# Constant-row factors fetched four trios at a time into idle aggregate space, then placed by the Scalar engine

A Trainium2 kernel in raw Bass, reviewed for correctness before it was run.

## The reference

~~~python
import numpy as np
import jax
import jax.numpy as jnp
def _softmax(x, axis=-1):
    return jax.nn.softmax(x, axis=axis)
def _gelu(x):
    return jax.nn.gelu(x, approximate=True)
def _silu(x):
    return jax.nn.silu(x)
def _sigmoid(x):
    return jax.nn.sigmoid(x)
def _layernorm(x, axis=-1, eps=1e-05):
    m = jnp.mean(x, axis=axis, keepdims=True)
    v = jnp.var(x, axis=axis, keepdims=True)
    return (x - m) / jnp.sqrt(v + eps)
def _scatter_add(tgt, idx, src, axis=0):
    return tgt.at[idx].add(src)
def _segment_sum(src, seg, n):
    return jax.ops.segment_sum(src, seg, n)
kernel_name = 'mk_gnn_resnorm_d1_gnn_r32_89f8e5'
def setup_inputs(seed: int=0):
    np.random.seed(seed)
    _w = jnp.asarray
    def _rec_inputs():
        import jax
        import jax.numpy as jnp
        _gk = jax.random.key(seed)
        x = -0.0002117 + 1 * jax.random.normal(jax.random.fold_in(_gk, 1), (10000, 512), jnp.float32)
        src = jax.random.randint(jax.random.fold_in(_gk, 2), (10000,), 0, 10000, jnp.int32)
        dst = jnp.minimum((10000 * jax.random.uniform(jax.random.fold_in(_gk, 3), (10000,)) ** 2.0).astype(jnp.int32), 9999)
        _o = jnp.argsort(dst, stable=True)
        src = src[_o]
        dst = dst[_o]
        return (x, src, dst)
    x, src, dst = _rec_inputs()
    def _L0_gnn_setup():
        import jax, jax.numpy as jnp
        import numpy as np
        from functools import partial
        N_NODES = 50000
        N_EDGES = 5000
        D = 512
        N_LAYERS = 8
        LN_EPS = 1e-05
        def _layer_norm(x, g, b):
            mu = jnp.mean(x, axis=-1, keepdims=True)
            var = jnp.mean(jnp.square(x - mu), axis=-1, keepdims=True)
            return (x - mu) * jax.lax.rsqrt(var + LN_EPS) * g + b
        key = jax.random.key(seed)
        ks = jax.random.split(key, 4)
        features = jax.random.normal(ks[0], (N_NODES, D), dtype=jnp.float32)
        src = jax.random.randint(ks[1], (N_EDGES,), 0, N_NODES, dtype=jnp.int64)
        dst = jax.random.randint(ks[2], (N_EDGES,), 0, N_NODES, dtype=jnp.int64)
        Ws = jax.random.normal(ks[3], (N_LAYERS, D, D), dtype=jnp.float32) * (1.0 / np.sqrt(D))
        bs = jnp.zeros((N_LAYERS, D), dtype=jnp.float32)
        ln_g = jnp.ones((N_LAYERS, D), dtype=jnp.float32)
        ln_b = jnp.zeros((N_LAYERS, D), dtype=jnp.float32)
        return {'features': features, 'src': src, 'dst': dst, 'Ws': Ws, 'bs': bs, 'ln_g': ln_g, 'ln_b': ln_b}
    _L0_gnn_all = _L0_gnn_setup()
    _L0_gnn_in = {k: v for k, v in _L0_gnn_all.items() if k in ('Ws', 'bs', 'ln_g', 'ln_b')}
    del _L0_gnn_all
    return {'x': x, 'src': src, 'dst': dst, 'L0_gnn_Ws': _L0_gnn_in['Ws'], 'L0_gnn_bs': _L0_gnn_in['bs'], 'L0_gnn_ln_g': _L0_gnn_in['ln_g'], 'L0_gnn_ln_b': _L0_gnn_in['ln_b']}
def reference(x, src, dst, L0_gnn_Ws, L0_gnn_bs, L0_gnn_ln_g, L0_gnn_ln_b):
    import jax
    import jax.numpy as jnp
    def _L0_gnn_ref(features, src, dst, Ws, bs, ln_g, ln_b):
        import jax, jax.numpy as jnp
        import numpy as np
        from functools import partial
        N_NODES = 50000
        N_EDGES = 5000
        D = 512
        N_LAYERS = 8
        LN_EPS = 1e-05
        def _layer_norm(x, g, b):
            mu = jnp.mean(x, axis=-1, keepdims=True)
            var = jnp.mean(jnp.square(x - mu), axis=-1, keepdims=True)
            return (x - mu) * jax.lax.rsqrt(var + LN_EPS) * g + b
        n = features.shape[0]
        ones_e = jnp.ones(src.shape[0], dtype=features.dtype)
        deg_out = jnp.clip(jax.ops.segment_sum(ones_e, src, num_segments=n), 1.0)
        deg_in = jnp.clip(jax.ops.segment_sum(ones_e, dst, num_segments=n), 1.0)
        norm_out = jax.lax.rsqrt(deg_out)[:, None]
        norm_in = jax.lax.rsqrt(deg_in)[:, None]
        def layer(h, params):
            W, b, g, beta = params
            h = h * norm_out
            agg = jax.ops.segment_sum(h[src], dst, num_segments=n)
            agg = agg * norm_in
            out = agg @ W + b
            out = _layer_norm(out, g, beta)
            out = jax.nn.gelu(out, approximate=False)
            return (out, None)
        h, _ = jax.lax.scan(layer, features, (Ws, bs, ln_g, ln_b))
        return h
    x = _layernorm(x + _L0_gnn_ref(x, src, dst, L0_gnn_Ws, L0_gnn_bs, L0_gnn_ln_g, L0_gnn_ln_b), axis=-1)
    return x
_drawn_inputs = setup_inputs
def setup_inputs(seed=0):
    import zlib
    import numpy as np
    out = dict(_drawn_inputs(seed))
    spreads = {'L0_gnn_bs': (0.0, 0.1), 'L0_gnn_ln_g': (1.0, 0.2), 'L0_gnn_ln_b': (0.0, 0.1)}
    factors = {}
    for name, (base, spread) in spreads.items():
        noise = np.random.default_rng([zlib.crc32(name.encode()), seed]).standard_normal(out[name].shape)
        drawn = base * np.exp(spread * noise) if base else spread * noise
        out[name] = jnp.asarray(drawn.astype(out[name].dtype))
    for name, factor in factors.items():
        out[name] = (out[name] * factor).astype(out[name].dtype)
    return out
~~~

## The kernel before

This version passed the check below.

Parts that the change does not touch are left out, as marked.

~~~python
import concourse.bass as bass
from concourse import mybir
from contextlib import ExitStack
N = 10000
E = 10000
D = 512
LAYERS = 8
EPS = 1e-5
P = 128
KB = D // P
ET = P - 1
NE = 80
NR = 80
PADDED = NR * P
GS = 5
SC = 8
RUN = 32
RUNS = 3
CR = RUN * P
UN = 2 * GS
AHEAD = 3
FS = 8
LATE = 4
COLS = 8
LEVELS = 3
SETS = LEVELS + 2
NC = 2 * SETS
SLACK = 768
ROWS = PADDED + 1024
NT = NE + UN
TRIO = 3
ITS_MIN, PAIRS_MIN, TRIOS_MIN = 1, 3, 2
BRIDGE = 9
PRIME = 8
CT = 8
CE = CT * P
CH = NE // CT
HT = 16
G = 4
LOOKUPS = LEVELS + 4
REAL = LEVELS
KEPT = {0: 0, 1: 1, 2: 2, 4: 3, 5: 4, 6: 5}
BY_SRC = (REAL, LEVELS + 2, LEVELS + 3)
VALUE_NO = (1, 2, 3, 1, 4, 5, 6)
LC = LAYERS - 1
FAC_STEPS = 8
KINDS = 5
FLY = 8
ROOT_AT = 4
f32, f32r, i32, bf16 = mybir.dt.float32, mybir.dt.float32r, mybir.dt.int32, mybir.dt.bfloat16
ALU = mybir.AluOpType
ACT = mybir.ActivationFunctionType
def done(n):
    return n + PRIME
def straight(q):
    return q < (LEVELS + 1) * CH or q % 3 == 2
def turns(q):
    return range(4 * q // 3, 4 * (q + 1) // 3)
def copied(q):
    return sum(not straight(i) for i in range(q))
def copy_no(a):
    return [q for q in range(LOOKUPS * CH) if not straight(q)][a]
def build(nc, x, src, dst, dst_prev, dst_row, Ws, bs, ln_g, ln_b, out):
    hbufs = [nc.dram_tensor(f"h_rows{i}", (ROWS, D), f32).ap() for i in range(2)]
    rank_d = nc.dram_tensor("node_rows", (P, NR), i32).ap()
    coef_d = nc.dram_tensor("row_factors", (KINDS, LC, SLACK + RUNS * CR), f32).ap()
    vec_d = nc.dram_tensor("row_vectors", (LAYERS, 2 * KINDS, D), f32).ap()
    abc_d = nc.dram_tensor("variance_terms", (LC, 3), f32).ap()
    outs_d = nc.dram_tensor("out_degrees", (PADDED, COLS), f32).ap()
    ctx = ExitStack()
    with ctx:
        def sb(n, s, d=f32):
            return ctx.enter_context(nc.sbuf_tensor(n, s, d))
        def sem(n):
            return ctx.enter_context(nc.semaphore(n))
        agg_t = sb("agg_t", [P, KB, PADDED])
        with nc.sbuf_tensor("dst_low_digits", [P, (NE - HT) // G, P, G], bf16) as kept_digits:
            dst_lo_a = kept_digits
# ... lines 79 to 83 left out
        with nc.sbuf_tensor("rows", [P, UN, D], f32) as gathered:
# ... lines 85 to 92 left out
        with nc.sbuf_tensor("sel", [P, GS, P], f32) as selections:
# ... lines 94 to 113 left out
        ps_g = ctx.enter_context(nc.psum_tensor("ps_a", [P, GS, KB, P], f32))
        ps_a = [ps_g[:, i, :, :] for i in range(GS)]
        ps_y = [ctx.enter_context(nc.psum_tensor(f"ps_y{i}", [P, D], f32)) for i in range(2)]
        ps_z = ctx.enter_context(nc.psum_tensor("ps_z", [P, D], f32))
# ... lines 118 to 252 left out
        GX = 4
# ... lines 254 to 293 left out
        fh_ok = sem("row_factors_high_made")
        fl_ok = sem("row_factors_low_made")
        vh_ok = sem("row_vectors_high_made")
        vl_ok = sem("row_vectors_low_made")
        fac_st = sem("row_factors_stored")
        fac_all = sem("row_factors_landed")
        fill_st = sem("row_factors_filled")
        co_in = sem("constant_factors_in")
        co_pe = sem("constant_products_done")
        co_h = sem("constant_gelu_done")
        co_st = [sem(f"constant_rows_stored{k}") for k in range(TRIO)]
        co_tick = sem("constant_ticks")
        hot_ok = sem("one_hots_made")
        hist_ok = sem("histograms_done")
        turn_ok = sem("one_hots_turned")
        turned = sem("turned_one_hots_kept")
        val_ok = sem("lookup_values_ready")
        lk_ok = sem("lookup_rows_out")
        lk_ev = sem("lookup_rows_copied")
# ... lines 313 to 381 left out
        block = ctx.enter_context(nc.Block())
        def within(value, low, high):
            return nc.s_assert_within(value, low, high,
                                      skip_runtime_bounds_check_because="ranks and counts of N nodes and E edges bound it")
        def layer_counts(eng, L, earlier=None):
            word = eng.value_load(lay_t[0:1, L:L + 1], min_val=0, max_val=(1 << 21) - 1)
            pairs = within(word & 255, 0, NR // 2 - PAIRS_MIN) + PAIRS_MIN
# ... lines 389 to 396 left out
            for value in counts[3:] if L > 1 else ():
                eng.compute_val(value)
            return counts
        def place(eng, n, most):
            return eng.value_load(at_t[0:1, n:n + 1], min_val=SLACK if n in (2, 3) else 0, max_val=most)
        def tile_at(first, group, size):
            return within(first + group * size, 0, NT - size)
        def column(eng, t, first_row):
            row = eng.value_load(q0[0:1, bass.ds(t, 1)])
            return within(row - first_row, 0, PADDED - P)
        def trio_row(rb, g):
            return within(rb - (g + 1) * (TRIO * P), 0, SLACK + PADDED - TRIO * P)
        def both(factors):
            return factors.bitcast(f32r).unsqueeze(0).to_broadcast([2, KINDS, TRIO * P])
        FULL = N // P
        TAIL = N - FULL * P
        QUADS = NR // GX
        TILES = [(t, P if t < FULL else TAIL) for t in range(FULL + 1)]
        ENDS = [1, 2, 4] + list(range(GX + GX, FULL - 2, GX)) + [FULL - 2, FULL + 1]
        GROUPS = list(zip([0] + ENDS[:-1], ENDS))
        def places(g):
            first = GROUPS[g][0] % (2 * FS)
            return slice(first, first + GROUPS[g][1] - GROUPS[g][0])
        @block.sync
        def _(sp):
            sp.dma_start(dst_i, dst).then_inc(h_st[1], 16)
            sp.dma_start(src_i, src).then_inc(h_st[0], 16)
            sp.dma_start(prev_i, dst_prev).then_inc(prev_in, 16)
            sp.dma_start(w_raw[0:2, 1, :], bs[0, :].partition_broadcast(2)).then_inc(b_in, 16)
            for tile, table in ((p_b, bs), (p_g, ln_g), (p_z, ln_b)):
                sp.dma_start(tile, table[0:LC, :]).then_inc(prm_in, 16)
            for n in range(4):
                sp.dma_start(w_ring[n], Ws[1, n * P:(n + 1) * P, :]).then_inc(uw_in[n], 16)
            sp.wait_ge(rows_clear, 1)
            sp.wait_ge(v_step, 10)
            for n in range(2):
                sp.dma_start(coef_d[n * 3:n * 3 + 2, :, 0:SLACK].rearrange("a l (b n) -> (a l) b n", b=2),
                             b_rows[32:32 + 2 * LC, 0:SLACK // 2].bitcast(f32).unsqueeze(1).to_broadcast([2 * LC, 2, SLACK // 2]))\
                  .then_inc(fill_st, 16)
            sp.dma_start(coef_d[2, :, :].rearrange("l (p n) -> p l n", n=P),
                         ones_w[0:(SLACK + RUNS * CR) // P, :].bitcast(f32).unsqueeze(1).to_broadcast([(SLACK + RUNS * CR) // P, LC, P]))\
              .then_inc(fill_st, 16)
            def clear(h):
                sp.dma_start(h.rearrange("(a p) n -> p a n", p=P),
                             zero_row.unsqueeze(1).to_broadcast([P, ROWS // P, D])).then_inc(h_clear, 16)
            clear(hbufs[0])
            sp.wait_ge(sc_ok, LEVELS * CH)
            sp.wait_ge(sturned, 4 * CH)
            sp.dma_start(l_b, bs[1:LAYERS, :]).then_inc(lb_in, 16)
            sp.dma_start(l_g, ln_g[1:LAYERS, :]).then_inc(lb_in, 16)
            sp.dma_start(l_v[:, 2, :], ln_b[1:LAYERS, :]).then_inc(lb_in, 16)
            for n in range(4, KB * LC):
                sp.wait_ge(u_mm, n - 3)
                sp.dma_start(w_ring[n % 4], Ws[1 + n // KB, n % KB * P:(n % KB + 1) * P, :]).then_inc(uw_in[n % 4], 16)
            sp.wait_ge(rank_ok, 1)
            sp.dma_start(rank_d, idx_f).then_inc(rank_st, 16)
            sp.wait_ge(u_mm, KB * LC)
            for n in range(KB):
                sp.dma_start(w_ring[n], Ws[0, n * P:(n + 1) * P, :]).then_inc(w0_in, 16)
# ... lines 456 to 461 left out
            for n in (0, 3):
                kinds = min(3, KINDS - n)
                sp.dma_start(vec_d[1:LAYERS, KINDS + n:KINDS + n + kinds, :], v_lo[:, 0:kinds, :].bitcast(f32)).then_inc(vec_st, 16)
            sp.wait_ge(us_ok, 2)
            sp.dma_start(abc_d, abc).then_inc(ab_st, 16)
            sp.wait_ge(ab_st, 16)
            sp.dma_start(abc_b, abc_d.partition_broadcast(P)).then_inc(ab_in, 16)
            sp.wait_ge(lay_ok, 1)
            chunks = place(sp, 5, RUNS)
            sp.sem_inc(fac_st, 16)
            with sp.Fori(0, chunks) as c:
                for n, made_ok, halves in ((0, fh_ok, fac_hi), (3, fl_ok, fac_lo)):
                    sp.wait_ge(made_ok, c * 2 + 2)
                    sp.sem_inc(sp_tick, 1)
                    sp.dma_start(coef_d[n:n + 2, :, bass.ds(c * CR + SLACK, CR)].rearrange("k l (p n) -> p (k l) n", n=RUN),
                                 halves.bitcast(f32).rearrange("p k l n -> p (k l) n")).then_inc(fac_st, 16)
            sp.wait_ge(fac_st, chunks * 32 + 16)
            sp.sem_inc(sp_tick, 1)
            sp.sem_inc(fac_all, 1)
            sp.wait_ge(fill_st, 48)
            sp.wait_ge(vec_st, 64)
            sp.wait_ge(h_clear, 32)
            sp.wait_ge(lay_ok, 1)
            sp.wait_ge(q0_ok, 1)
            rb = place(sp, 3, ROWS)
            qb = place(sp, 2, ROWS)
            def weights(L, q):
# ... lines 489 to 522 left out
            def load(q):
                sp.dma_start(agg_t[:, :, bass.ds(q * D, D)],
                             x[bass.ds(q * D, D), :].rearrange("(k p) n -> p k n", p=P)).then_inc(x_in, 16)
            sp.wait_ge(lo_ok, done(base + late + 1))
            sp.sem_inc(sp_tick, 1)
            with sp.Fori(spare, QUADS - 1) as q:
                load(q)
            with sp.Fori(0, spare) as q:
                sp.wait_ge(lo_ok, done(base + q * GX + GX))
                sp.sem_inc(sp_tick, 1)
                load(q)
            sp.wait_ge(lo_ok, done(base + pairs * 2 + 2))
            sp.sem_inc(sp_tick, 1)
            at = (QUADS - 1) * D
            for k in range(FULL % GX):
                sp.dma_start(agg_t[:, k, at:at + D], x[at + k * P:at + k * P + P, :]).then_inc(x_in, 16)
            sp.dma_start(final_rows(FULL, TAIL), x[FULL * P:N, :]).then_inc(x_in, 16)
            for t, n in TILES:
# ... lines 541 to 544 left out
        def _(pool):
# ... lines 546 to 548 left out
            g.iota(ramp, pattern=[[1, P], [0, G]], base=0, channel_multiplier=0,
                   allow_small_or_imprecise_dtypes=True).then_inc(p_step, 1)
            g.memset(zero_row, 0.0).then_inc(rows_clear, 1)
            g.memset(ident_f, 0.0).then_inc(p_step, 1)
# ... lines 553 to 599 left out
            def whole(values):
                link(g.tensor_scalar(values, values, float(3 << 22), None, ALU.add))
                link(g.tensor_scalar(values, values, float(-(3 << 22)), None, ALU.add))
            def scaled(out, values, offset, size):
                link(g.tensor_scalar(out, values, offset, 1.0 / size, ALU.add, ALU.mult))
            def less(out, a, b):
# ... lines 606 to 663 left out
            def turn(L, table, freed, landed=None):
                for k in range(UN):
# ... lines 666 to 670 left out
                    if k == 6 and L > 0:
                        pool.wait_ge(co_pe, landed * TRIO)
                        pool.sem_inc(tick, 1)
                    if k > 6 and L > 0:
                        pool.wait_ge(co_st[k - 7], landed * 16 + 16)
                        pool.sem_inc(tick, 1)
                    g.indirect_dma_start(out=rows[:, k, :], out_offset=None, in_=table[:, :],
                                         in_offset=bass.IndirectOffsetOnAxis(ap=slot[:, k:k + 1], axis=0))\
                     .then_inc(g_in[k], 16)
            def load_factors(L, n):
                own = coef_d[:, L - 1, bass.ds(trio_row(rb, n), TRIO * P)]
                g.dma_start(co_fac.rearrange("r a n -> r (a n)"), both(own)).then_inc(co_in, 16)
            def sum_stage(L, table, its, ib, pb, constants):
                landed = None
                if L > 0:
                    with pool.Fori(1, constants[0]) as n:
                        pool.wait_ge(co_pe, (constants[1] + n) * TRIO)
                        pool.sem_inc(tick, 1)
                        load_factors(L, n)
                    stored(pb * 2)
                    landed = constants[0] + constants[1]
                first = ib * UN + done(-GS)
                last = its * UN + first
                pool.compute_val(last)
                with pool.Fori(first, last, UN) as freed:
                    turn(L, table, freed, landed)
            def low(j, c, k):
                pool.wait_ge(hi_ok, done(j + 1))
                pool.sem_inc(tick, 1)
                g.tensor_tensor(s_lo[:, k, :, :], agg_t[:, :, bass.ds(c * P, P)], s_hi[:, k, :, :].bitcast(f32),
                                ALU.subtract).then_inc(lo_ok, 1)
            def inverse(j, k):
                pool.wait_ge(mv_ok, done(j + 1))
                pool.sem_inc(tick, 1)
                g.tensor_scalar(var[:, k:k + 1], mv[:, k, 1:2], EPS, None, ALU.add).then_inc(var_ok, 1)
                pool.wait_ge(var_ok, done(j + 1))
                g.tensor_tensor(rstd[:, k:k + 1], var[:, k:k + 1], mhalf[:, :], ALU.pow).then_inc(rs_ok, 1)
            def w_stage(pairs, pb):
                base, nb = pb * 2, pairs * 2
                low(base, 0, 0)
                low(base + 1, 1, 1)
                with pool.Fori(0, pairs - 1) as pair:
                    c = pair * 2
                    for k in range(2):
                        low(base + c + k + 2, c + k + 2, k)
                        inverse(base + c + k, k)
                inverse(base + nb - 2, 0)
                inverse(base + nb - 1, 1)
            def stored(n):
                for k in range(2):
                    pool.wait_ge(h_st[k], 16 + n * 8)
                    pool.sem_inc(tick, 1)
            counts, rb = layer_counts(pool, 0), place(pool, 3, ROWS)
            for L in range(LAYERS):
                pairs, its, trios, pb, ib, cb = counts
                sum_stage(L, hbufs[(L - 1) % 2] if L > 0 else x, its, ib, pb, (trios, cb))
                if L + 1 < LAYERS:
                    counts = layer_counts(pool, L + 1, counts)
                if L + 1 < LAYERS:
                    pool.wait_ge(agg_ok, done(ib * UN + its * UN))
                    pool.sem_inc(tick, 1)
                    pool.wait_ge(sel_ok, ib * UN + its * UN + (L + 1) * AHEAD)
                    pool.sem_inc(tick, 1)
                    if L == 0:
                        pool.wait_ge(fac_all, 1)
                    g.dma_start(co_vec, vec_d[L + 1, :, :].bitcast(f32r)).then_inc(co_in, 16)
                    load_factors(L + 1, 0)
                w_stage(pairs, pb)
            g.engine_nop().then_inc(lo_ok, 2)
            stored(pb * 2 + pairs * 2)
            pool.wait_ge(rank_in, 16)
            def gather(t, n):
                if t >= FS:
                    pool.wait_ge(f_sum, t - FS + 1)
                g.indirect_dma_start(out=rows[0:n, t % FS, :], out_offset=None, in_=hbufs[(LAYERS - 1) % 2][:, :],
                                     in_offset=bass.IndirectOffsetOnAxis(ap=idx_f[0:n, t:t + 1], axis=0))\
                 .then_inc(hf_in[t % FS], 16)
            for t, n in TILES[0:FS]:
# ... lines 749 to 757 left out
        def _(dve):
# ... lines 759 to 762 left out
            def link(ins):
                steps[0] += 1
                ins.then_inc(v_step, 1)
                dve.wait_ge(v_step, steps[0])
            v.memset(ones_w[:, :].bitcast(f32), 1.0).then_inc(v_step, 1)
            v.memset(b_rows[:, :].bitcast(f32), 0.0).then_inc(v_step, 1)
            v.memset(zcol[:, :], 0.0).then_inc(v_step, 1)
            v.memset(idx_now[:, NE:], 0.0).then_inc(v_step, 1)
# ... lines 771 to 804 left out
            dve.wait_ge(b_in, 16)
            v.tensor_copy(b_rows[0:2, :], w_raw[0:2, 1, :]).then_inc(bh_ok, 1)
            dve.wait_ge(bh_ok, 1)
            dve.wait_ge(p_step, 15)
# ... lines 809 to 834 left out
            def mask(q):
# ... lines 836 to 844 left out
                if q >= 2:
                    dve.wait_ge(rd_ok, q - 1)
                v.tensor_tensor(masked[:, q % 2, :], seen, low[:, own], ALU.mult).then_inc(mk_ok, 1)
            def take(q):
                n, c = divmod(q, CH)
# ... lines 850 to 861 left out
                if n < LEVELS:
                    link(v.tensor_scalar(flag_c[:, q % 2, :], ps_r[q % 2][:, 0:CT], float(P), None, ALU.is_ge))
                v.tensor_copy(look[:, KEPT[n], own], ps_r[q % 2][:, 0:CT]).then_inc(fl_ev, 1)
                if n < LEVELS:
                    if q >= 2:
# ... lines 867 to 901 left out
            def rank_step(c):
                if c == 0:
# ... lines 904 to 907 left out
                    v.tensor_tensor(cls[:, SETS + 1:NC, :], scans[:, 1:SETS, :],
                                    mixed.unsqueeze(1).to_broadcast([NR, SETS - 1, P]), ALU.mult).then_inc(v_step, 1)
                    v.tensor_tensor(cls[:, SETS - 1, :], sets[:, 0, :], plain, ALU.mult).then_inc(v_step, 1)
                    for k in range(1, SETS):
# ... lines 912 to 1083 left out
            def indices(L, t, half):
                table = idx_h if L > 0 else idx_now
                v.tensor_copy(slot[:, half * GS:half * GS + GS], table[:, bass.ds(t, GS)]).then_inc(ix_ok, GS)
            for half in range(2):
                indices(0, first_tile + half * GS, half)
# ... lines 1089 to 1096 left out
            link(v.tensor_tensor(q0[:, :], scan_q[0:1, :], past_q[0:1, :], ALU.add))
            v.tensor_copy(at_t[0:1, 2:3], q0[0:1, bass.ds(first_tile, 1)]).then_inc(q0_ok, 1)
            dve.wait_ge(q0_ok, 1)
            qb = place(dve, 2, ROWS)
# ... lines 1101 to 1107 left out
            with dve.Fori(0, groups) as group:
                for h in range(2):
# ... lines 1110 to 1112 left out
                    for hot, n, digits in ((sum_p, 0, P), (sum_n, 1, RUNS * RUN)):
                        form = [P, digits, G]
                        v.tensor_tensor(hot[:, h, :, :], ramp[:, 0:digits, :],
                                        spot_b[:, n, own].unsqueeze(1).to_broadcast(form), ALU.is_equal).then_inc(ss_hot, 1)
                    dve.wait_ge(ss_hot, group * 4 + (h * 2 + 2))
                    form = [P, 3, RUNS * RUN, G]
                    v.tensor_tensor(sum_v[:, h, :, :, :], sum_n[:, h, :, :].unsqueeze(1).to_broadcast(form),
                                    pieces[:, 4:7, own].unsqueeze(2).to_broadcast(form), ALU.mult).then_inc(ss_sel, 1)
            dve.wait_ge(ss_done, 1)
            cols = RUNS * RUN
# ... lines 1123 to 1157 left out
            def first_tiles(L):
                for half in range(2):
                    if L > 0:
                        indices(L, first_mixed + half * GS, half)
                tile = first_mixed if L > 0 else first_tile
                for k in range(AHEAD - 1):
                    select(tile + k, k).then_inc(sel_ok, 1)
            def zero_tail(at):
                v.tensor_copy(agg_t[:, :, bass.ds(at * P, 2 * P)],
                              zcol[:, :].unsqueeze(2).to_broadcast([P, KB, 2 * P])).then_inc(v_tail, 1)
            def sum_stage(L, its, pb, ib, nb, constants):
                base = pb * 2
                dve.wait_ge(lo_ok, done(base))
                dve.sem_inc(dve_tick, 1)
                zero_tail(nb - 2)
                v.memset(agg_t[:, :, 0:1], 0.0).then_inc(zero_ok, 1)
                if L == 0:
                    zero_tail(nb - 4)
                    dve.wait_ge(v_tail, 2)
                    dve.wait_ge(zero_ok, 1)
                    v.tensor_copy(agg_t[:, :, bass.ds(within(rb - qb, 0, PADDED - 1), 1)], zcol[:, :].unsqueeze(2)).then_inc(zero_ok, 1)
                tile, first_row = (first_mixed, rb) if L > 0 else (first_tile, qb)
                def tiles():
                    with dve.Fori(0, its) as group:
                        t = tile_at(tile, group, UN)
                        i = ib * UN + group * UN
                        for k in range(UN):
# ... lines 1185 to 1203 left out
                def bias():
                    dve.wait_ge(b_in, (L + 1) * 16)
                    dve.sem_inc(dve_tick, 1)
                    v.tensor_copy(b_rows[0:2, :], b_raw[0:2, 0, :]).then_inc(bh_ok, 1)
                    dve.wait_ge(bh_ok, L + 1)
                    v.scalar_tensor_tensor(b_rows[0:2, :], b_rows[0:2, :].bitcast(f32), negm[:, :], b_raw[0:2, 0, :],
                                           ALU.mult, ALU.add).then_inc(b_ok, 1)
                if L > 0:
                    for q in range(KB):
                        chunk(q)
                    bias()
                    trios, cb = constants
                    dve.wait_ge(co_pe, (cb + trios) * TRIO)
                    dve.sem_inc(dve_tick, 1)
                select(tile + AHEAD - 1, AHEAD - 1).then_inc(sel_ok, 1)
                if L > 0:
                    dve.wait_ge(co_h, done((cb + trios) * TRIO))
                    dve.sem_inc(dve_tick, 1)
                tiles()
                if L + 1 < LAYERS:
                    dve.wait_ge(ix_ok, ib * UN + its * UN + (L + 1) * UN)
                    dve.wait_ge(sel_ok, ib * UN + its * UN + (L + 1) * AHEAD)
                    dve.sem_inc(dve_tick, 1)
                    first_tiles(L + 1)
# ... lines 1228 to 1238 left out
            def scale(j, k):
# ... lines 1240 to 1242 left out
                v.scalar_tensor_tensor(ps_t[k], ps_t[k], rstd[:, k:k + 1], bet,
                                       ALU.mult, ALU.add).then_inc(u_ok, 1)
            def w_stage(L, pairs, pb):
                base, nb = pb * 2, pairs * 2
                dve.wait_ge(gb_in, (L + 1) * 32)
# ... lines 1248 to 1268 left out
            def add(t, n):
                dve.wait_ge(hf_in[t % FS], 16 * (t // FS + 1))
                own = final_rows(t, n)
                v.tensor_tensor(own, own, rows[0:n, t % FS, :], ALU.add).then_inc(f_sum, 1)
            def spread(t, n):
                dve.wait_ge(f_sum, t + 1)
# ... lines 1275 to 1298 left out
        def _(act):
# ... lines 1300 to 1304 left out
            for n in range(2 * CH):
                u, table = n // 2, (dst_hi_t, dst_lo_t)[n % 2]
                rows_n = (NR, P)[n % 2]
                act.wait_ge(turn_ok, n + 1)
                a.activation(table[:, u * CE:u * CE + CE], ps_l[n % 2][0:rows_n, :], ACT.Copy).then_inc(turned, 1)
            act.wait_ge(outs_ok, 1)
            act.dma_start(outs_d.rearrange("(a b) c -> a b c", b=P), outs_c).then_inc(outs_st, 16)
            act.wait_ge(z_ok, 1)
            a.activation(p_b, p_b, ACT.Gelu).then_inc(c_ok, 1)
            def copy(q):
                c = copied(q)
                act.wait_ge(lk_ok, q + 1)
                if c >= 2:
                    act.wait_ge(mk_ok, copy_no(c - 2) + 1)
                a.activation(stage[:, c % 2, :], ps_l[q % 2], ACT.Copy).then_inc(lk_ev, 1)
            def turn(m):
                table = (src_hi_t, src_lo_t)[m % 2]
                rows_n = (NR, P)[m % 2]
                act.wait_ge(sturn_ok, m + 1)
                a.activation(table[:, m // 2 * D:m // 2 * D + D], ps_z[0:rows_n, :], ACT.Copy).then_inc(sturned, 1)
            for q in range(LEVELS * CH):
                for m in turns(q):
                    turn(m)
            act.wait_ge(ct_ok, 1)
            a.activation(c_cols.rearrange("p k (l n) -> p k l n", n=9)[:, :, :, 0],
                         ps_z[:, 0:KB * LC].rearrange("p (k l) -> p k l", l=LC), ACT.Copy).then_inc(cz_ok, 1)
            for q in range((LEVELS + 1) * CH, LOOKUPS * CH):
                if q == (LEVELS + 2) * CH:
                    act.wait_ge(u_mm, KB * LC)
                    act.wait_ge(lb_in, 48)
                    a.activation(l_u, ps_z[0:LC, :], ACT.Copy).then_inc(u_ev, 1)
                if q == (LEVELS + 3) * CH + ROOT_AT - 1:
                    act.wait_ge(deg_ok, 1)
# ... lines 1338 to 1342 left out
            act.wait_ge(lb_in, 48)
            a.activation(v_hi, l_v, ACT.Copy).then_inc(vh_ok, 1)
            act.wait_ge(w0_in, 16 * KB)
            for n in range(KB):
                a.activation(w_hi[:, n, :], w_ring[n], ACT.Copy).then_inc(wh_ok, 1)
            act.wait_ge(lay_ok, 1)
            act.wait_ge(q0_ok, 1)
            chunks = place(act, 5, RUNS)
            with act.Fori(0, chunks) as c:
# ... lines 1352 to 1356 left out
                for n, factor in ((1, root), (0, vari)):
                    act.wait_ge(fac_ok, c * 2 + (2 - n))
                    act.sem_inc(act_tick, 1)
                    a.activation(fac_hi[:, n, :, :], factor, ACT.Copy).then_inc(fh_ok, 1)
            act.preload_act_table(ACT.Gelu)
            def hold(s, n):
                act.wait_ge(s, n)
                act.sem_inc(act_tick, 1)
            first_tile, first_mixed = place(act, 0, NE), place(act, 1, NE)
            qb, rb = place(act, 2, ROWS), place(act, 3, ROWS)
            def constant_trio(L, n, g):
                row = trio_row(rb, g)
                def store(k):
                    hold(co_h, done(n * TRIO + k + 1))
                    act.dma_start(hbufs[L % 2][bass.ds(row + k * P, P), :], co_out[:, k, :]).then_inc(co_st[k], 16)
                for k in range(TRIO):
                    hold(co_pe, n * TRIO + k + 1)
                    hold(co_st[k], n * 16 + 16)
                    a.activation(co_out[:, k, :], ps_co[k], ACT.Gelu).then_inc(co_h, 1)
                    if k > 0:
                        store(k - 1)
                store(TRIO - 1)
            def constant_stage(L, trios, cb):
                with act.Fori(0, trios) as g:
                    constant_trio(L, cb + g, g)
            def sum_stage(L, its, pb, ib):
                hold(lo_ok, done(pb * 2))
                act.wait_ge(v_tail, L + 2)
                act.wait_ge(zero_ok, L + 2)
                tile, first_row = (first_mixed, rb) if L > 0 else (first_tile, qb)
                with act.Fori(0, its) as group:
                    t = tile_at(tile, group, UN)
                    for k in range(UN):
# ... lines 1390 to 1395 left out
            def high(j, c, k):
                hold(y_ok, done(j - 1))
                a.activation(s_hi[:, k, :, :], agg_t[:, :, bass.ds(c * P, P)], ACT.Copy).then_inc(hi_ok, 1)
            def gelu(j, j_pair, k, last, at):
                hold(u_ok, done(j + 1))
                hold(h_st[k], j_pair * 8 + 16)
                a.activation(made[k], ps_t[k], ACT.Gelu).then_inc(h_ok, 1)
                if last:
                    hold(h_ok, done(j + 1))
                    act.dma_start(hbufs[(LAYERS - 1) % 2][at, :], made[k]).then_inc(h_st[k], 16)
            def w_stage(L, pairs, its, pb, ib):
                base, nb = pb * 2, pairs * 2
                hold(b_ok, done(L + 1))
# ... lines 1409 to 1411 left out
                for n in range(3):
                    high(base + n, n, n % 2)
                with act.Fori(0, pairs - 2) as pair:
                    c = pair * 2
                    for k in range(2):
                        j = base + c
                        high(j + k + 3, c + k + 3, 1 - k)
                        gelu(j + k, j, k, L + 1 == LAYERS, bass.ds(within(rb + (c + k) * P, 0, ROWS - P), P))
                high(base + nb - 1, nb - 1, 1)
                for n in range(4, 0, -1):
                    gelu(base + nb - n, base + nb - n - n % 2, n % 2, L + 1 == LAYERS,
                         bass.ds(within(rb + (nb - n) * P, 0, ROWS - P), P))
            counts = layer_counts(act, 0)
            for L in range(LAYERS):
                pairs, its, trios, pb, ib, cb = counts
                if L > 0:
                    constant_stage(L, trios, cb)
                sum_stage(L, its, pb, ib)
                if L + 1 < LAYERS:
                    counts = layer_counts(act, L + 1, counts)
                w_stage(L, pairs, its, pb, ib)
            def add_eps(q):
                own = places(q)
                act.wait_ge(f_mv, GROUPS[q][1])
                a.activation(f_var[:, own], f_mean[:, own, 1], ACT.Copy, bias=EPS).then_inc(f_ve, 1)
            def result(q):
                act.wait_ge(f_sh, q + 1)
# ... lines 1439 to 1448 left out
        def _(pe):
# ... lines 1450 to 1529 left out
            def multiply(n):
# ... lines 1531 to 1534 left out
                mm(ps_z[0:LC, :], c_cols[:, n % KB, at:at + LC], w_ring[n % 4], start=n == 0,
                   stop=n == KB * LC - 1).then_inc(u_mm, 1)
            def lookup(n, between=None):
                first = n * CH
# ... lines 1539 to 1566 left out
            def row_starts():
                pe.wait_ge(sums_ok, 1)
                mm(ps_y[1][0:NR, 0:NC], before_p[0:NR, 0:NR], row_sums, start=True, stop=False)
                mm(ps_y[1][0:NR, 0:NC], ones[0:NR, 0:NR], row_past, start=False, stop=True).then_inc(pre_ok, 1)
                mm(ps_y[1][0:NR, 16:16 + NC], ones[0:NR, 0:NR], row_sums, start=True, stop=True).then_inc(pre_ok, 1)
            def turn_ranks():
                pe.wait_ge(fid_ok, 1)
                nc.tensor.transpose(ps_y[1][:, P:P + NR], fidx, ident_f[0:NR, 0:NR]).then_inc(fidt_ok, 1)
            def places(n):
                marks = keep[:, n * SETS:n * SETS + SETS, :].rearrange("p a b -> p (a b)")
                mm(ps_y[1][:, 0:SETS * NE], before_b, marks, start=True, stop=True).then_inc(place_ok, 1)
                mm(ps_z[:, 0:SETS * NE], ones_b, marks, start=True, stop=True).then_inc(place_ok, 1)
            def first_places():
                pe.wait_ge(keep_ok, 1)
# ... lines 1581 to 1603 left out
            mm(ps_f[2][:, 0:NE], upto_b, new_b, start=True, stop=True)
            mm(ps_f[3][:, 0:NE], ones_b, new_b, start=True, stop=True).then_inc(rel_ok, 1)
            sums = ps_f[0][:, 0:3 * RUNS * RUN]
            nothing = zero_row.bitcast(bf16)[:, 0:3 * RUNS * RUN]
            pe.wait_ge(ss_sel, 1)
            mm(sums, ident_b, nothing, start=True, stop=False)
            with pe.Fori(0, groups) as group:
                for h in range(2):
                    pe.wait_ge(ss_sel, group * 2 + (h + 1))
                    pe.sem_inc(pe_tick, 1)
                    for j in range(G):
                        m = mm(sums.rearrange("p (a b) -> p a b", a=3), sum_p[:, h, :, j], sum_v[:, h, :, :, j],
                               start=False, stop=False)
                    m.then_inc(ss_mm, 1)
            mm(sums, ident_b, nothing, start=False, stop=True).then_inc(ss_done, 1)
            def constant_stage(L, pb, trios, cb):
                pe.wait_ge(t_ok, done(pb * 2))
                pe.sem_inc(pe_tick, 1)
                with pe.Fori(0, trios) as g:
                    pe.wait_ge(co_in, (cb + g) * 16 + (L + 1) * 16)
                    pe.sem_inc(pe_tick, 1)
                    for k in range(TRIO):
                        pe.wait_ge(co_h, done((cb + g) * TRIO - TRIO + k + 1))
                        pe.sem_inc(pe_tick, 1)
                        mm(ps_co[k], co_fac[:, k, :], co_vec, start=True, stop=True).then_inc(co_pe, 1)
            def sum_stage(L, its, ib):
                with pe.Fori(0, its) as group:
                    for k in range(UN):
                        i = ib * UN + group * UN
                        pe.wait_ge(sel_ok, i + (L * AHEAD + k + 1))
                        pe.sem_inc(pe_tick, 1)
                        pe.wait_ge(g_in[k], (ib + group + 1) * 16)
                        pe.sem_inc(pe_tick, 1)
                        for b in range(KB):
                            m = mm(ps_a[k % GS][:, b, :], rows[:, k, b * P:(b + 1) * P], sel[:, k % GS, :],
                                   start=True, stop=True)
                        m.then_inc(agg_ok, 1)
            def bridge(L, pb):
# ... lines 1642 to 1645 left out
                for _ in range(BRIDGE):
                    mm(ps_y[0][:, :], ones_w[:, :], b_rows[:, :], start=True, stop=True)
            def w_stage(L, pairs, pb):
                base = pb * 2
                pe.wait_ge(w_ok, done(L * KB + KB))
# ... lines 1651 to 1653 left out
                with pe.Fori(0, pairs) as pair:
                    c = pair * 2
                    for k in range(2):
# ... lines 1657 to 1662 left out
                        for b in range(KB):
                            mm(ps_y[k][:, :], s_hi[:, k, b, :], w_hi[:, b, :], start=False, stop=False)
                            mm(ps_y[k][:, :], s_hi[:, k, b, :], w_lo[:, b, :], start=False, stop=False)
                        pe.wait_ge(lo_ok, done(j + k + 1))
                        pe.sem_inc(pe_tick, 1)
                        for b in range(KB):
# ... lines 1669 to 1680 left out
def kernel(x, src, dst, L0_gnn_Ws, L0_gnn_bs, L0_gnn_ln_g, L0_gnn_ln_b):
# ... lines 1682 to 1696 left out
    args = [nc.dram_tensor(k, v.shape, mybir.dt.from_np(v.dtype), kind="ExternalInput").ap()
            for k, v in arrays.items()]
    args.append(nc.dram_tensor("out_0", (N, D), f32, kind="ExternalOutput").ap())
# ... lines 1700 to 1702 left out
~~~

## The change

The constant stage used to fetch each trio's row factors from DRAM with its own small DMA, issued only after the previous trio's products were done. This version fetches the factors of all trios after the first in blocks of four, at the end of the previous layer's weight stage, into the part of `agg_t` that is idle until the next aggregation. The Scalar engine then copies each trio's 384 columns into `co_fac`, so the latency of a DMA leaves the per-trio loop. `coef_d` gets a front pad so the last block may run below the first row, and the clearing of `agg_t` moves behind the last constant product.

~~~diff
--- before.py
+++ after.py
@@ -28,8 +28,10 @@
 SLACK = 768
 ROWS = PADDED + 1024
 NT = NE + UN
 TRIO = 3
+QUAD = 4
+PAD = (QUAD + 1) * TRIO * P - SLACK
 ITS_MIN, PAIRS_MIN, TRIOS_MIN = 1, 3, 2
 BRIDGE = 9
 PRIME = 8
 CT = 8
@@ -62,9 +64,9 @@
     return [q for q in range(LOOKUPS * CH) if not straight(q)][a]
 def build(nc, x, src, dst, dst_prev, dst_row, Ws, bs, ln_g, ln_b, out):
     hbufs = [nc.dram_tensor(f"h_rows{i}", (ROWS, D), f32).ap() for i in range(2)]
     rank_d = nc.dram_tensor("node_rows", (P, NR), i32).ap()
-    coef_d = nc.dram_tensor("row_factors", (KINDS, LC, SLACK + RUNS * CR), f32).ap()
+    coef_d = nc.dram_tensor("row_factors", (KINDS, LC, PAD + SLACK + RUNS * CR), f32).ap()
     vec_d = nc.dram_tensor("row_vectors", (LAYERS, 2 * KINDS, D), f32).ap()
     abc_d = nc.dram_tensor("variance_terms", (LC, 3), f32).ap()
     outs_d = nc.dram_tensor("out_degrees", (PADDED, COLS), f32).ap()
     ctx = ExitStack()
@@ -299,8 +301,10 @@
         fac_all = sem("row_factors_landed")
         fill_st = sem("row_factors_filled")
         co_in = sem("constant_factors_in")
         co_pe = sem("constant_products_done")
+        quad_in = sem("later_factors_in")
+        fac_up = sem("later_factors_placed")
         co_h = sem("constant_gelu_done")
         co_st = [sem(f"constant_rows_stored{k}") for k in range(TRIO)]
         co_tick = sem("constant_ticks")
         hot_ok = sem("one_hots_made")
@@ -405,10 +409,13 @@
             row = eng.value_load(q0[0:1, bass.ds(t, 1)])
             return within(row - first_row, 0, PADDED - P)
         def trio_row(rb, g):
             return within(rb - (g + 1) * (TRIO * P), 0, SLACK + PADDED - TRIO * P)
-        def both(factors):
-            return factors.bitcast(f32r).unsqueeze(0).to_broadcast([2, KINDS, TRIO * P])
+        def both(factors, size):
+            return factors.bitcast(f32r).unsqueeze(0).to_broadcast([2, KINDS, size])
+        def quads_of(trios):
+            return within((trios + (QUAD - 2)) >> 2, 1, (N // (TRIO * P) + QUAD - 1) // QUAD)
+        quad_fac = agg_t[0:2 * KINDS, :, :].rearrange("p a n -> p (a n)")
         FULL = N // P
         TAIL = N - FULL * P
         QUADS = NR // GX
         TILES = [(t, P if t < FULL else TAIL) for t in range(FULL + 1)]
@@ -429,13 +436,13 @@
                 sp.dma_start(w_ring[n], Ws[1, n * P:(n + 1) * P, :]).then_inc(uw_in[n], 16)
             sp.wait_ge(rows_clear, 1)
             sp.wait_ge(v_step, 10)
             for n in range(2):
-                sp.dma_start(coef_d[n * 3:n * 3 + 2, :, 0:SLACK].rearrange("a l (b n) -> (a l) b n", b=2),
-                             b_rows[32:32 + 2 * LC, 0:SLACK // 2].bitcast(f32).unsqueeze(1).to_broadcast([2 * LC, 2, SLACK // 2]))\
+                sp.dma_start(coef_d[n * 3:n * 3 + 2, :, 0:PAD + SLACK].rearrange("a l (b n) -> (a l) b n", n=TRIO * P),
+                             b_rows[32:32 + 2 * LC, 0:TRIO * P].bitcast(f32).unsqueeze(1).to_broadcast([2 * LC, QUAD + 1, TRIO * P]))\
                   .then_inc(fill_st, 16)
             sp.dma_start(coef_d[2, :, :].rearrange("l (p n) -> p l n", n=P),
-                         ones_w[0:(SLACK + RUNS * CR) // P, :].bitcast(f32).unsqueeze(1).to_broadcast([(SLACK + RUNS * CR) // P, LC, P]))\
+                         ones_w[0:(PAD + SLACK + RUNS * CR) // P, :].bitcast(f32).unsqueeze(1).to_broadcast([(PAD + SLACK + RUNS * CR) // P, LC, P]))\
               .then_inc(fill_st, 16)
             def clear(h):
                 sp.dma_start(h.rearrange("(a p) n -> p a n", p=P),
                              zero_row.unsqueeze(1).to_broadcast([P, ROWS // P, D])).then_inc(h_clear, 16)
@@ -472,9 +479,9 @@
             with sp.Fori(0, chunks) as c:
                 for n, made_ok, halves in ((0, fh_ok, fac_hi), (3, fl_ok, fac_lo)):
                     sp.wait_ge(made_ok, c * 2 + 2)
                     sp.sem_inc(sp_tick, 1)
-                    sp.dma_start(coef_d[n:n + 2, :, bass.ds(c * CR + SLACK, CR)].rearrange("k l (p n) -> p (k l) n", n=RUN),
+                    sp.dma_start(coef_d[n:n + 2, :, bass.ds(c * CR + PAD + SLACK, CR)].rearrange("k l (p n) -> p (k l) n", n=RUN),
                                  halves.bitcast(f32).rearrange("p k l n -> p (k l) n")).then_inc(fac_st, 16)
             sp.wait_ge(fac_st, chunks * 32 + 16)
             sp.sem_inc(sp_tick, 1)
             sp.sem_inc(fac_all, 1)
@@ -677,17 +684,21 @@
                     g.indirect_dma_start(out=rows[:, k, :], out_offset=None, in_=table[:, :],
                                          in_offset=bass.IndirectOffsetOnAxis(ap=slot[:, k:k + 1], axis=0))\
                      .then_inc(g_in[k], 16)
             def load_factors(L, n):
-                own = coef_d[:, L - 1, bass.ds(trio_row(rb, n), TRIO * P)]
-                g.dma_start(co_fac.rearrange("r a n -> r (a n)"), both(own)).then_inc(co_in, 16)
+                own = coef_d[:, L - 1, bass.ds(trio_row(rb, n) + PAD, TRIO * P)]
+                g.dma_start(co_fac.rearrange("r a n -> r (a n)"), both(own, TRIO * P)).then_inc(co_in, 16)
+            def load_quads(L, trios, end):
+                pool.wait_ge(lo_ok, done(end))
+                pool.sem_inc(tick, 1)
+                size = QUAD * TRIO * P
+                with pool.Fori(0, quads_of(trios)) as q:
+                    row = within(rb - q * size - (QUAD + 1) * (TRIO * P) + PAD, 0, PADDED)
+                    g.dma_start(quad_fac[:, bass.ds(q * size, size)].bitcast(f32r),
+                                both(coef_d[:, L - 1, bass.ds(row, size)], size)).then_inc(quad_in, 16)
             def sum_stage(L, table, its, ib, pb, constants):
                 landed = None
                 if L > 0:
-                    with pool.Fori(1, constants[0]) as n:
-                        pool.wait_ge(co_pe, (constants[1] + n) * TRIO)
-                        pool.sem_inc(tick, 1)
-                        load_factors(L, n)
                     stored(pb * 2)
                     landed = constants[0] + constants[1]
                 first = ib * UN + done(-GS)
                 last = its * UN + first
@@ -704,17 +715,19 @@
                 pool.sem_inc(tick, 1)
                 g.tensor_scalar(var[:, k:k + 1], mv[:, k, 1:2], EPS, None, ALU.add).then_inc(var_ok, 1)
                 pool.wait_ge(var_ok, done(j + 1))
                 g.tensor_tensor(rstd[:, k:k + 1], var[:, k:k + 1], mhalf[:, :], ALU.pow).then_inc(rs_ok, 1)
-            def w_stage(pairs, pb):
+            def w_stage(L, pairs, pb, trios):
                 base, nb = pb * 2, pairs * 2
                 low(base, 0, 0)
                 low(base + 1, 1, 1)
                 with pool.Fori(0, pairs - 1) as pair:
                     c = pair * 2
                     for k in range(2):
                         low(base + c + k + 2, c + k + 2, k)
                         inverse(base + c + k, k)
+                if L + 1 < LAYERS:
+                    load_quads(L + 1, trios, base + nb)
                 inverse(base + nb - 2, 0)
                 inverse(base + nb - 1, 1)
             def stored(n):
                 for k in range(2):
@@ -734,9 +747,9 @@
                     if L == 0:
                         pool.wait_ge(fac_all, 1)
                     g.dma_start(co_vec, vec_d[L + 1, :, :].bitcast(f32r)).then_inc(co_in, 16)
                     load_factors(L + 1, 0)
-                w_stage(pairs, pb)
+                w_stage(L, pairs, pb, counts[2])
             g.engine_nop().then_inc(lo_ok, 2)
             stored(pb * 2 + pairs * 2)
             pool.wait_ge(rank_in, 16)
             def gather(t, n):
@@ -1164,15 +1177,17 @@
                     select(tile + k, k).then_inc(sel_ok, 1)
             def zero_tail(at):
                 v.tensor_copy(agg_t[:, :, bass.ds(at * P, 2 * P)],
                               zcol[:, :].unsqueeze(2).to_broadcast([P, KB, 2 * P])).then_inc(v_tail, 1)
+            def clear(nb):
+                zero_tail(nb - 2)
+                v.memset(agg_t[:, :, 0:1], 0.0).then_inc(zero_ok, 1)
             def sum_stage(L, its, pb, ib, nb, constants):
                 base = pb * 2
                 dve.wait_ge(lo_ok, done(base))
                 dve.sem_inc(dve_tick, 1)
-                zero_tail(nb - 2)
-                v.memset(agg_t[:, :, 0:1], 0.0).then_inc(zero_ok, 1)
                 if L == 0:
+                    clear(nb)
                     zero_tail(nb - 4)
                     dve.wait_ge(v_tail, 2)
                     dve.wait_ge(zero_ok, 1)
                     v.tensor_copy(agg_t[:, :, bass.ds(within(rb - qb, 0, PADDED - 1), 1)], zcol[:, :].unsqueeze(2)).then_inc(zero_ok, 1)
@@ -1214,8 +1229,9 @@
                     bias()
                     trios, cb = constants
                     dve.wait_ge(co_pe, (cb + trios) * TRIO)
                     dve.sem_inc(dve_tick, 1)
+                    clear(nb)
                 select(tile + AHEAD - 1, AHEAD - 1).then_inc(sel_ok, 1)
                 if L > 0:
                     dve.wait_ge(co_h, done((cb + trios) * TRIO))
                     dve.sem_inc(dve_tick, 1)
@@ -1363,8 +1379,13 @@
                 act.wait_ge(s, n)
                 act.sem_inc(act_tick, 1)
             first_tile, first_mixed = place(act, 0, NE), place(act, 1, NE)
             qb, rb = place(act, 2, ROWS), place(act, 3, ROWS)
+            def place_factors(n, g):
+                hold(co_pe, n * TRIO)
+                at = (((g - 1) >> 2) * QUAD + (QUAD - 1) - ((g - 1) & (QUAD - 1))) * (TRIO * P)
+                a.activation(co_fac.rearrange("r a n -> r (a n)"),
+                             quad_fac[:, bass.ds(within(at, 0, 2 * PADDED), TRIO * P)], ACT.Copy).then_inc(fac_up, 1)
             def constant_trio(L, n, g):
                 row = trio_row(rb, g)
                 def store(k):
                     hold(co_h, done(n * TRIO + k + 1))
@@ -1375,10 +1396,13 @@
                     a.activation(co_out[:, k, :], ps_co[k], ACT.Gelu).then_inc(co_h, 1)
                     if k > 0:
                         store(k - 1)
                 store(TRIO - 1)
-            def constant_stage(L, trios, cb):
-                with act.Fori(0, trios) as g:
+            def constant_stage(L, trios, cb, qb):
+                constant_trio(L, cb, 0)
+                hold(quad_in, qb * 16)
+                with act.Fori(1, trios) as g:
+                    place_factors(cb + g, g)
                     constant_trio(L, cb + g, g)
             def sum_stage(L, its, pb, ib):
                 hold(lo_ok, done(pb * 2))
                 act.wait_ge(v_tail, L + 2)
@@ -1420,13 +1444,15 @@
                 high(base + nb - 1, nb - 1, 1)
                 for n in range(4, 0, -1):
                     gelu(base + nb - n, base + nb - n - n % 2, n % 2, L + 1 == LAYERS,
                          bass.ds(within(rb + (nb - n) * P, 0, ROWS - P), P))
-            counts = layer_counts(act, 0)
+            counts, qb = layer_counts(act, 0), 0
             for L in range(LAYERS):
                 pairs, its, trios, pb, ib, cb = counts
                 if L > 0:
-                    constant_stage(L, trios, cb)
+                    qb = quads_of(trios) + qb
+                    act.compute_val(qb)
+                    constant_stage(L, trios, cb, qb)
                 sum_stage(L, its, pb, ib)
                 if L + 1 < LAYERS:
                     counts = layer_counts(act, L + 1, counts)
                 w_stage(L, pairs, its, pb, ib)
@@ -1616,17 +1642,21 @@
                                start=False, stop=False)
                     m.then_inc(ss_mm, 1)
             mm(sums, ident_b, nothing, start=False, stop=True).then_inc(ss_done, 1)
             def constant_stage(L, pb, trios, cb):
+                def trio(n):
+                    for k in range(TRIO):
+                        pe.wait_ge(co_h, done(n * TRIO - TRIO + k + 1))
+                        pe.sem_inc(pe_tick, 1)
+                        mm(ps_co[k], co_fac[:, k, :], co_vec, start=True, stop=True).then_inc(co_pe, 1)
                 pe.wait_ge(t_ok, done(pb * 2))
                 pe.sem_inc(pe_tick, 1)
-                with pe.Fori(0, trios) as g:
-                    pe.wait_ge(co_in, (cb + g) * 16 + (L + 1) * 16)
+                pe.wait_ge(co_in, L * 32)
+                trio(cb)
+                with pe.Fori(1, trios) as n:
+                    pe.wait_ge(fac_up, cb + n - (L - 1))
                     pe.sem_inc(pe_tick, 1)
-                    for k in range(TRIO):
-                        pe.wait_ge(co_h, done((cb + g) * TRIO - TRIO + k + 1))
-                        pe.sem_inc(pe_tick, 1)
-                        mm(ps_co[k], co_fac[:, k, :], co_vec, start=True, stop=True).then_inc(co_pe, 1)
+                    trio(cb + n)
             def sum_stage(L, its, ib):
                 with pe.Fori(0, its) as group:
                     for k in range(UN):
                         i = ib * UN + group * UN
~~~

## The check

The check is the build for the chip, then a run in the instruction-level simulator with its race detector on. The run must end, and the outputs must be finite and agree with the reference within bounds. The ways it can end:

A. it passes
B. a data race: two accesses to the same memory (SBUF, PSUM or DRAM) that nothing orders, a PSUM bank conflict among them
C. a semaphore race: a wait that different increments can meet, or an increment or clear that is not ordered with a wait and can change what the wait sees
D. deadlock or hang: instructions wait on each other for ever, whether the build finds the cycle, the simulator stops, or the run times out
E. NaN or inf turns up in an output or on the way
F. wrong values: finite, but they differ from the reference by more than the check allows
G. a read of memory that was never written or still holds another tile's data, or an access out of bounds
H. the build refuses the kernel: no space, an operand or instruction that the hardware rules do not allow, or a check of the builder such as low-precision accumulation
I. the chip stops the program with an error

## The review, before the run

**Block addressing.** `PAD` = 5·384 − 768 = 1152. Trio g = 1+4q+j lies at `rb` − (2+4q+j)·384 + PAD. Block q starts at `rb` − (5+4q)·384 + PAD, so the offset inside it is (3−j)·384, which is what `place_factors` computes. The lowest start is 768 − 1920 + 1152 = 0. At most 7 blocks take 10752 of 40960 columns. Safe.

**Fills.** The zero fill covers 1920 = 5·384 columns. The ones fill needs 14208/128 = 111 partitions. Both fit.

**`co_in`.** There are two DMAs per layer, so `L * 32` is right.

**`fac_up`.** Earlier layers contribute cb − (L−1), so `cb + n - (L - 1)` is right.

**`quad_in`.** The running sum of `quads_of` times 16 matches one increment of 16 per block.

**`co_fac`.** ACT overwrites it after `hold(co_pe, n * TRIO)`. The next layer's Pool DMA follows the wait on `agg_ok` for the whole sum stage, which PE runs after its constant stage. Ordered. The factors were already rounded to f32r, so the extra copy should not change them.

**`quad_fac` inside `agg_t`.** The DMA waits `lo_ok >= done(base + nb)`, and each `low` waited for its `hi_ok`, so both readers of the old aggregates are finished. DVE's `clear(nb)` follows `co_pe` for all trios. ACT's aggregate writes follow `quad_in`, `v_tail` and `zero_ok`. The counts L+2 still hold. DVE has no visible wait on `v_tail` or `zero_ok` between `clear` and its tile loop when L > 0. That is a smaller doubt, because part of the loop is not shown.

**Least trusted: the name `qb` in the ACT block.** The block first sets `qb, rb = place(act, 2, ROWS), place(act, 3, ROWS)`, where `qb` is the row at which layer 0's aggregation starts. ACT's `sum_stage` is a closure that reads it: `tile, first_row = (first_mixed, rb) if L > 0 else (first_tile, qb)`.

The change adds `counts, qb = layer_counts(act, 0), 0` in that same function, to count blocks. Python looks the name up at the call, so `sum_stage(0, ...)` gets `first_row = 0`. The `if L > 0` update has not run, and nothing restores the row. DVE has its own `qb` and still uses the right origin.

`column` returns `row - first_row`, so ACT's layer-0 columns move up by the true `qb`. That is at least SLACK = 768. The `within` guard skips its runtime check, so it does not correct this.

ACT therefore places the layer-0 sums far above columns 0..nb·128. `high` and `low` then read those columns in all four blocks. DVE has cleared only column 0, the tail tiles and one boundary column. If DVE's tile loop carries a boundary column, as its `first_row` suggests, it would read a missing column as early as the second tile.

Bytes no earlier phase wrote hold NaN. Setup tables may share `agg_t`, but tables of `NR` = 80 rows would leave 48 partitions untouched. NaN should therefore reach `s_hi` and the matmuls. If the leftovers happen to be finite, layer 0 is simply wrong.

If late tiles had rows above 10240 − 128, their windows would leave the block. Such a window passes column 10240, spills into the next block, and from the last block runs past the tensor. The Trainium skill's SBUF page says such an access continues along the same partition into the next allocation. That could first appear as a race or a bounds error, but probably later than the NaN.

No wait depends on these columns. The new waits match their increments, so a hang is unlikely.

Chances: A 3%, B 14%, C 1%, D 2%, E 45%, F 18%, G 15%, H 1%, I 1%.

Forecast: E

## The result

The version read memory that it had not written, or went out of bounds.

~~~text
RuntimeError: Attempt to read data for sbuf tensor agg_t (id: 6) accessed memory that's partially uninitialized
~~~

## The repair

A later version passed the same check. Against the failing version:

~~~diff
--- before.py
+++ after.py
@@ -1391,21 +1391,21 @@
                     hold(co_h, done(n * TRIO + k + 1))
                     act.dma_start(hbufs[L % 2][bass.ds(row + k * P, P), :], co_out[:, k, :]).then_inc(co_st[k], 16)
                 for k in range(TRIO):
                     hold(co_pe, n * TRIO + k + 1)
                     hold(co_st[k], n * 16 + 16)
                     a.activation(co_out[:, k, :], ps_co[k], ACT.Gelu).then_inc(co_h, 1)
                     if k > 0:
                         store(k - 1)
                 store(TRIO - 1)
-            def constant_stage(L, trios, cb, qb):
+            def constant_stage(L, trios, cb, quads):
                 constant_trio(L, cb, 0)
-                hold(quad_in, qb * 16)
+                hold(quad_in, quads * 16)
                 with act.Fori(1, trios) as g:
                     place_factors(cb + g, g)
                     constant_trio(L, cb + g, g)
             def sum_stage(L, its, pb, ib):
                 hold(lo_ok, done(pb * 2))
                 act.wait_ge(v_tail, L + 2)
                 act.wait_ge(zero_ok, L + 2)
                 tile, first_row = (first_mixed, rb) if L > 0 else (first_tile, qb)
                 with act.Fori(0, its) as group:
@@ -1439,25 +1439,25 @@
                     c = pair * 2
                     for k in range(2):
                         j = base + c
                         high(j + k + 3, c + k + 3, 1 - k)
                         gelu(j + k, j, k, L + 1 == LAYERS, bass.ds(within(rb + (c + k) * P, 0, ROWS - P), P))
                 high(base + nb - 1, nb - 1, 1)
                 for n in range(4, 0, -1):
                     gelu(base + nb - n, base + nb - n - n % 2, n % 2, L + 1 == LAYERS,
                          bass.ds(within(rb + (nb - n) * P, 0, ROWS - P), P))
-            counts, qb = layer_counts(act, 0), 0
+            counts, quads = layer_counts(act, 0), 0
             for L in range(LAYERS):
                 pairs, its, trios, pb, ib, cb = counts
                 if L > 0:
-                    qb = quads_of(trios) + qb
-                    act.compute_val(qb)
-                    constant_stage(L, trios, cb, qb)
+                    quads = quads_of(trios) + quads
+                    act.compute_val(quads)
+                    constant_stage(L, trios, cb, quads)
                 sum_stage(L, its, pb, ib)
                 if L + 1 < LAYERS:
                     counts = layer_counts(act, L + 1, counts)
                 w_stage(L, pairs, its, pb, ib)
             def add_eps(q):
                 own = places(q)
                 act.wait_ge(f_mv, GROUPS[q][1])
                 a.activation(f_var[:, own], f_mean[:, own, 1], ACT.Copy, bias=EPS).then_inc(f_ve, 1)
             def result(q):
~~~

## Which parts matter

Each of these was run through the same check:

- only the part of the repair at lines 1400 to 1402 (from `def constant_stage(L, trios, cb, qb):`) of the failing version: read memory that it had not written, or went out of bounds, as before
- only the part of the repair at lines 1448 to 1448 (from `counts, qb = layer_counts(act, 0), 0`) of the failing version: deadlocked ("DeadlockException: Deadlock detected! / simulate(): machine quiescent with 5 timeline(s) still parked — deadlock: /   core 0 I-10399: parked on SemWait { wait: SyncWait { sync_type: semaphore, id: 145, ant_name: Some("later_factors_in"), wait_mode: sem_ge_reg, wait_value: None, wait_reg: Some("Activation_tmp_10396") }, receive_overhead_ns: 4 }")
- the repair without its part at lines 1400 to 1402 (from `def constant_stage(L, trios, cb, qb):`) of the failing version: passed the check
- the repair without its part at lines 1452 to 1454 (from `qb = quads_of(trios) + qb`) of the failing version: deadlocked ("DeadlockException: Deadlock detected! / simulate(): machine quiescent with 5 timeline(s) still parked — deadlock: /   core 0 I-10399: parked on SemWait { wait: SyncWait { sync_type: semaphore, id: 145, ant_name: Some("later_factors_in"), wait_mode: sem_ge_reg, wait_value: None, wait_reg: Some("Activation_tmp_10396") }, receive_overhead_ns: 4 }")

## Why

**The fault.** One name in the ACT block means two things. The block first binds `qb, rb = place(act, 2, ROWS), place(act, 3, ROWS)`. There `qb` is the row at which layer 0's aggregation starts, and `place` bounds it below by `SLACK`, which is 768.

The change then adds `counts, qb = layer_counts(act, 0), 0` in the same function, to start a count of factor blocks. `sum_stage` is a closure over that variable: `tile, first_row = (first_mixed, rb) if L > 0 else (first_tile, qb)`. It looks the name up when called, so layer 0 gets `first_row = 0`. Later layers take `rb` and are untouched.

**From there to the message.** `column` returns `row - first_row`. The body of ACT's tile loop is left out, but `first_row` serves this subtraction. With 0, ACT's layer-0 columns lie at least 768 columns, or six tiles, too far right in `agg_t`. `within` skips its runtime check.

DVE has its own `qb` and clears the tails, column 0 and the boundary column at the right places. Some of the columns that ACT should have filled stay unwritten, and a later read of them gives "accessed memory that's partially uninitialized" for `agg_t`. The message does not name the reader. It may be DVE's tile loop, partly left out, or `high`.

**The repair.** It renames the counter to `quads` in three places, and the runs separate them.

- **Line 1448.** Changed alone, it ends the uninitialised read, because `qb` keeps its row through layer 0. The run then deadlocks on `later_factors_in`.
- **Lines 1452 to 1454.** Without them, `qb = quads_of(trios) + qb` adds the block count to the row. The wait `hold(quad_in, qb * 16)` then asks for at least 16·769 = 12304.
  - In ACT's code order that wait stands in layer 1's `constant_stage`, after `constant_trio(L, cb, 0)`.
  - Pool's `load_quads` for layer 1 comes earlier, in layer 0's `w_stage`, and gives at most 7·16 = 112. Pool's next increments come in layer 1's `w_stage`, after its `sum_stage`.
  - All seven layers together give at most 784, so no order of events could satisfy the wait.
- **Lines 1400 to 1402.** They rename a parameter. Alone they leave the failure as it was, and the repair without them passes. They are cosmetic.

Line 1448 and lines 1452 to 1454 together are enough. The runs show that lines 1452 to 1454 are needed. Line 1448 is needed by the code, since without it `quads` has no starting value and `qb` is still 0 in layer 0, but the repair without that line alone was not run. They cure the fault: `sum_stage` gets the true row again, and nothing in the check is bypassed. The block fetch, the pad, `place_factors` and the moved `clear` are unchanged in the passing version, so they are not at fault.

**Not settled.** The runs do not show which instruction read first, the actual value of `qb`, or whether late ACT windows also ran past the end of the tensor.

## On a chip

By the code, yes: ACT would put layer 0's sums in the wrong columns of `agg_t` and later stages would use whatever bytes lay in the right ones, so the output would most likely be wrong with no error from this cause. If a late window passed the end of the tensor, the Trainium skill's page on SBUF says the access runs on into the next allocation in that partition. No chip run is shown.

## The review in hindsight

The review named the cause, the reused `qb` in the ACT block, and the wrong layer-0 columns, but forecast E and gave G only 15%.

The step that went wrong is "NaN should therefore reach `s_hi` and the matmuls", drawn from "Bytes no earlier phase wrote hold NaN". It assumed that the read itself would be let through and that the failure would first appear as a NaN value. Its own argument already contained the earlier event: DVE or `high` reading columns that nothing had written. A read of never-written memory is case G, and it comes before any arithmetic on the result.

The review tied G mainly to windows past the end of the tensor. The message speaks of uninitialised data in `agg_t`, not of a bound. The remark that setup tables might leave 48 partitions untouched fits the word "partially", though the runs do not confirm that detail.

The checks of `co_in`, `fac_up`, block offsets and fills agree with the repaired version, where those lines are unchanged and pass.

## What to carry to other kernels

When a change adds a counter to a long builder function, search that function for every earlier binding of the name and every closure that reads it. A nested function sees the value at the time of its call, so a new binding can redirect an address far from the edited lines. Rename every use together: here the renamed initial value without the renamed update turned the bad read into a deadlock. When forecasting the symptom of missing writes, stop at the first read of the missing bytes, since that read can fail before any NaN travels onward.
